# A change to a kernel

A Trainium2 kernel in Tile for eight cores. Each change is traced through the code before it is run; then its result is given, and at the end why.

## The inputs

From the reference program:

~~~python
kernel_name = 'mk_recurrent_d2_jaxref_r8_0ba7a1'
~~~

The reference program's inputs, by name, type and shape, before any split over the cores:

~~~text
L0_attn_x: bfloat16 [4, 256, 512]
L0_attn_wq: bfloat16 [512, 512]
L0_attn_wk: bfloat16 [512, 512]
L0_attn_wv: bfloat16 [512, 512]
L0_attn_wo: bfloat16 [512, 512]
L0_ffn_gate_w: bfloat16 [8, 512]
L0_ffn_gate_b: bfloat16 [8]
L0_ffn_expert_w: bfloat16 [8, 512, 512]
L0_ffn_expert_b: bfloat16 [8, 512]
L1_attn_w_qkv: bfloat16 [768, 512]
L1_attn_b_qkv: bfloat16 [768]
L1_attn_w_dense: bfloat16 [512, 512]
L1_attn_b_dense: bfloat16 [512]
L1_ffn_router_w: bfloat16 [4, 512]
L1_ffn_A: bfloat16 [4, 16, 512]
L1_ffn_B: bfloat16 [4, 512, 16]
~~~

## The kernel

This version passes the check below.

~~~python
import numpy as np
import ml_dtypes
import concourse.bass as bass
from concourse import mybir
from concourse.libnrt import (
    PhysicalAddress,
    get_dma_mask_from_physical,
    logical_to_physical_core_id,
)
F32 = mybir.dt.float32
BF = mybir.dt.bfloat16
H = mybir.dt.float16
U32 = mybir.dt.uint32
ALU = mybir.AluOpType
ACTF = mybir.ActivationFunctionType
AX = mybir.AxisListType
NEG = -1.0e30
EPS = 1e-5
def input_shard_spec():
    return {
        "L0_attn_x": (("core_a", "core_b"), None, None),
        "L0_attn_wq": ("hbm", None),
        "L0_attn_wk": ("hbm", None),
        "L0_attn_wv": ("hbm", None),
        "L1_attn_w_qkv": ("hbm", None),
        "L1_attn_b_qkv": ("hbm",),
    }
def _tables():
    p = np.arange(128)
    th = np.arange(256).astype(np.float32)
    inv = (1.0 / np.float32(1e6) ** (np.arange(0, 16, 2, dtype=np.float32) / np.float32(16))).astype(np.float32)
    fr = (th[:, None] * inv[None, :]).astype(np.float32)
    emb = np.concatenate([fr, fr], -1)
    c1, s1 = np.cos(emb), np.sin(emb)
    s1 = np.concatenate([-s1[:, :8], s1[:, 8:]], -1)
    c0, s0 = np.cos(th), np.sin(th)
    tab = np.zeros((128, 80), np.float32)
    for b in range(2):
        r = p + 128 * b
        tab[:, 3 * b], tab[:, 3 * b + 1], tab[:, 3 * b + 2] = c0[r], s0[r], -s0[r]
        tab[:, 16 + 16 * b : 32 + 16 * b] = c1[r]
        tab[:, 48 + 16 * b : 64 + 16 * b] = s1[r]
    cst = np.zeros((128, 520), np.float32)
    cst[:, 0:128] = np.eye(128)
    cst[:, 256:384] = np.where(p[None, :] > p[:, None], NEG, 0)
    cst[:, 384:512] = np.where(p[:, None] > p[None, :], NEG, 0)
    cst[:, 512:520] = np.arange(8)[None, :]
    return tab, cst.astype(ml_dtypes.bfloat16)
def _pair_target(arm):
    me = arm.logical
    rank = me % 8
    dst = me - rank + (rank ^ 1)
    ps, pd = _phys(arm, me), _phys(arm, dst)
    return PhysicalAddress.from_phys(pd), get_dma_mask_from_physical(ps, pd)
def _phys(arm, logical):
    return logical_to_physical_core_id(logical, arm.node_id_4, trn_type="TRN2")
def _to_zero(arm, rank):
    me = arm.logical - arm.logical % 8 + rank
    ps, pd = _phys(arm, me), _phys(arm, arm.logical - arm.logical % 8)
    return PhysicalAddress.from_phys(pd), get_dma_mask_from_physical(ps, pd)
def kernel(tc, ins, outs):
    nc = tc.nc
    v, s, g, te, sy = nc.vector, nc.scalar, nc.gpsimd, nc.tensor, nc.sync
    tab_np, cst_np = _tables()
    tab_d = nc.inline_tensor(tab_np, name="tab_d")
    cst_d = nc.inline_tensor(cst_np, name="cst_d")
    idh_d = nc.inline_tensor(np.eye(128, dtype=np.float16), name="idh_d")
    x = ins["L0_attn_x"]
    out = outs[0]
    groups = [list(range(8))]
    ENG = mybir.EngineType
    with (
        tc.sbuf_pool(name="one", bufs=1) as one,
        tc.sbuf_pool(name="wk", bufs=2) as wk,
        tc.psum_pool(name="psA", bufs=7) as psA,
        tc.psum_pool(name="psB", bufs=1) as psB,
    ):
        xt = [one.tile([128, 512], BF, name=f"x{b}") for b in range(2)]
        sy.dma_start(out=xt[0][:], in_=x[0, 0:128, :])
        s.dma_start(out=xt[1][:], in_=x[0, 128:256, :])
        half = s.partition_id() % 2
        xo_ = one.tile([128, 512], BF, name="xown")
        s.dma_start(out=xo_[:], in_=x[0, bass.ds(half * 128, 128), :])
        cst = one.tile([128, 520], BF, name="cst")
        idh = one.tile([128, 128], H, name="idh")
        sy.dma_start(out=idh[:], in_=idh_d[:, :])
        warm = one.tile([128, 1], F32, name="warm")
        g.memset(warm[:], 0.0)
        s.activation(warm[:], warm[:], ACTF.Tanh)
        tab = one.tile([128, 80], F32, name="tab")
        s.dma_start(out=tab[:], in_=tab_d[:, :])
        s.dma_start(out=cst[:], in_=cst_d[:, :])
        def wT(name, src, rows):
            t = one.tile([128, 4, rows], BF, name=name)
            sy.dma_start_transpose(out=t[:], in_=src)
            return t
        def wN(name, src):
            n = src.shape[0] // 128
            t = one.tile([128, n, 512], BF, name=name)
            sy.dma_start(out=t[:], in_=src.rearrange("(o p) c -> p o c", p=128))
            return t
        gw = one.tile([12, 512], BF, name="gw")
        gb = one.tile([128, 8], BF, name="gb")
        eb = one.tile([8, 512], BF, name="eb")
        bq = one.tile([1, 384], BF, name="bq")
        bd = one.tile([1, 512], BF, name="bd")
        bn = one.tile([128, 4, 4, 16], BF, name="bn")
        s.dma_start(out=gw[0:8, :], in_=ins["L0_ffn_gate_w"][:, :])
        s.dma_start(out=gw[8:12, :], in_=ins["L1_ffn_router_w"][:, :])
        s.dma_start(out=gb[:], in_=ins["L0_ffn_gate_b"][:].unsqueeze(0).to_broadcast([128, 8]))
        wkT = wT("wkT", ins["L0_attn_wk"][:, :], 256)
        wqT = wT("wqT", ins["L0_attn_wq"][:, :], 256)
        wvT = wT("wvT", ins["L0_attn_wv"][:, :], 256)
        ewT = []
        for e in range(8):
            ewT.append(wT(f"ewT{e}", ins["L0_ffn_expert_w"][e, :, :], 512))
            if e == 0:
                sy.dma_start(out=eb[:], in_=ins["L0_ffn_expert_b"][:, :])
        woT = wT("woT", ins["L0_attn_wo"][:, :], 512)
        wqkvT = wT("wqkvT", ins["L1_attn_w_qkv"][:, :], 384)
        aT = wT("aT", ins["L1_ffn_A"][:, :, :].flatten_outer_dims(), 64)
        sy.dma_start(out=bq[:], in_=ins["L1_attn_b_qkv"][:].unsqueeze(0))
        wdn = wN("wdn", ins["L1_attn_w_dense"][:, :])
        sy.dma_start(out=bd[:], in_=ins["L1_attn_b_dense"][:].unsqueeze(0))
        for e in range(4):
            sy.dma_start(out=bn[:, :, e, :], in_=ins["L1_ffn_B"][e, :, :].rearrange("(o p) r -> p o r", p=128))
        idb = cst[:, 0:128]
        triS2, triS, triT = cst[:, 128:384], cst[:, 256:384], cst[:, 384:512]
        ms = tc.manual_schedule(engines={ENG.PE, ENG.DVE, ENG.Activation, ENG.Pool})
        ms.__enter__()
        onesb = one.tile([128, 128], BF, name="onesb")
        g.memset(onesb[:], 1.0)
        kpads, qpads = [], []
        for i, val in enumerate((-4.0, -16.0)):
            kp = one.tile([128, 2, 16, 32], H, name=f"kp{i}")
            qp = one.tile([128, 2, 16, 32], H, name=f"qp{i}")
            kpads.append(kp)
            qpads.append(qp)
        ev = [one.tile([128, 7, 256], BF, name=f"ev{i}") for i in range(2)]
        def pads(i):
            g.memset(kpads[i][:], 0.0)
            g.memset(kpads[i][:, :, :, 16:17], (-4.0, -16.0)[i])
            g.memset(qpads[i][:], 0.0)
        pads(0)
        mhalf = one.tile([128, 1], F32, name="mhalf")
        v.memset(mhalf[:], -0.5)
        def rstd(mv, name):
            rs = one.tile([128, 1], F32, name="rs" + name)
            ve = wk.tile([128, 1], F32, name="ve")
            v.tensor_scalar(ve[:], mv[:, 1:2], EPS, None, op0=ALU.add)
            g.tensor_tensor(rs[:], ve[:], mhalf[:], op=ALU.pow)
            return rs
        def layernorm(src, name):
            st = wk.tile([128, 6], F32, name="st")
            mv = one.tile([128, 2], F32, name="mv" + name)
            v.bn_stats(st[:], src)
            v.bn_aggr(mv[:], st[:])
            return mv, rstd(mv, name)
        def normed(src, mv, rs, name):
            xn = one.tile([128, 512], H, name="xn" + name)
            v.tensor_scalar(xn[:], src, mv[:, 0:1], rs[:], op0=ALU.subtract, op1=ALU.mult)
            return xn
        def transpose4(dst, src, copy):
            ps = psA.tile([128, 4, 128], H, name="psa")
            for c in range(4):
                te.transpose(ps[:, c, :], src[:, c * 128 : (c + 1) * 128], idh[:])
            copy(dst, ps[:])
        def vcopy(d, a):
            v.tensor_copy(d, a)
        def scopy(d, a):
            s.activation(d, a, ACTF.Copy)
        xnT = one.tile([128, 4, 2, 128], H, name="xnT")
        mv_a, rs_a = layernorm(xt[0][:], "00")
        st1 = wk.tile([128, 6], F32, name="st")
        v.bn_stats(st1[:], xt[1][:])
        xn_a = normed(xt[0][:], mv_a, rs_a, "00")
        mv_b = one.tile([128, 2], F32, name="mv01")
        v.bn_aggr(mv_b[:], st1[:])
        rs_b = rstd(mv_b, "01")
        transpose4(xnT[:, :, 0, :], xn_a[:], vcopy)
        xn_b = normed(xt[1][:], mv_b, rs_b, "01")
        transpose4(xnT[:, :, 1, :], xn_b[:], vcopy)
        va0 = one.tile([128, 2, 16, 17], H, name="va0")
        g.memset(va0[:, :, :, 16:17], 1.0)
        va1 = one.tile([128, 2, 4, 17], H, name="va1")
        g.memset(va1[:, :, :, 16:17], 1.0)
        iota8 = one.tile([128, 8], F32, name="iota8")
        g.tensor_copy(iota8[:], cst[:, 512:520])
        for t in ev:
            g.memset(t[:], 0.0)
        def proj(w, b):
            ps = psA.tile([128, 256], F32, name="psa")
            for c in range(4):
                te.matmul(ps[:], lhsT=xnT[:, c, b, :], rhs=w[:, c, :], start=c == 0, stop=c == 3)
            return ps
        def rope0(ps, b, pad, between):
            pv = ps[:].rearrange("p (h n t) -> p h n t", n=8, t=2)
            a = wk.tile([128, 16, 8, 2], F32, name="ra")
            s.activation(a[:], pv, ACTF.Copy, scale=tab[:, 3 * b : 3 * b + 1])
            o = pad[:, b, :, 0:16].rearrange("p h (n t) -> p h n t", t=2)
            v.scalar_tensor_tensor(o[:, :, :, 0], pv[:, :, :, 1], tab[:, 3 * b + 2 : 3 * b + 3], a[:, :, :, 0], op0=ALU.mult, op1=ALU.add)
            between()
            v.scalar_tensor_tensor(o[:, :, :, 1], pv[:, :, :, 0], tab[:, 3 * b + 1 : 3 * b + 2], a[:, :, :, 1], op0=ALU.mult, op1=ALU.add)
            between()
        def turn(dst, pad, b, scale, copy):
            ps = psA.tile([128, 4, 128], H, name="psa")
            for c in range(4):
                te.transpose(ps[:, c, :], pad[:, b, 4 * c : 4 * c + 4, :].rearrange("p h r -> p (h r)"), idh[:])
            if copy is s:
                s.activation(dst[:, :, b, :], ps[:], ACTF.Copy, scale=scale)
            else:
                v.tensor_scalar(dst[:, :, b, :], ps[:], scale, None, op0=ALU.mult)
        gT = one.tile([128, 4, 12], BF, name="gT")
        xTo = one.tile([128, 4, 128], BF, name="xTo")
        def top(lg):
            m8 = wk.tile([128, 8], F32, name="m8")
            i8 = wk.tile([128, 8], U32, name="i8")
            f8 = wk.tile([128, 8], F32, name="f8")
            v.max(m8[:], lg)
            yield
            v.max_index(i8[:], m8[:], lg)
            yield
            v.tensor_copy(f8[:], i8[:])
            yield
            tops.append((m8, f8))
        tops = []
        oh = one.tile([128, 8], BF, name="oh")
        psls = []
        def gate_steps():
            st = wk.tile([128, 6], F32, name="st")
            mv0 = one.tile([128, 2], F32, name="mvown")
            v.bn_stats(st[:], xo_[:])
            yield
            v.bn_aggr(mv0[:], st[:])
            yield
            rs0 = rstd(mv0, "own")
            yield
            psl = psls[0]
            t8 = wk.tile([128, 8], F32, name="t8")
            v.tensor_scalar(t8[:], psl[:, 1, :], mv0[:, 0:1], None, op0=ALU.mult)
            yield
            lg = wk.tile([128, 8], F32, name="lg")
            v.tensor_tensor(lg[:], psl[:, 0, :], t8[:], op=ALU.subtract)
            yield
            v.scalar_tensor_tensor(lg[:], lg[:], rs0[:], gb[:], op0=ALU.mult, op1=ALU.add)
            yield
            yield from top(lg[:])
            v.tensor_scalar(oh[:], iota8[:], tops[0][1][:, 0:1], None, op0=ALU.is_equal)
            yield
        gate = gate_steps()
        def gstep():
            next(gate, 0)
        def nop():
            pass
        kT0 = one.tile([128, 4, 2, 128], H, name="kT0")
        qT0 = one.tile([128, 4, 2, 128], H, name="qT0")
        pk0 = proj(wkT, 0)
        rope0(pk0, 0, kpads[0], nop)
        pq0 = proj(wqT, 0)
        rope0(pq0, 0, qpads[0], nop)
        psg = psB.tile([128, 4, 12], BF, name="psb")
        for c in range(4):
            te.transpose(psg[:, c, :], gw[:, c * 128 : (c + 1) * 128], cst[0:12, 0:12])
        scopy(gT[:], psg[:])
        turn(kT0, kpads[0], 0, 1.0, s)
        pk1 = proj(wkT, 1)
        psx = psB.tile([128, 4, 128], BF, name="psb")
        for c in range(4):
            te.transpose(psx[:, c, :], xo_[:, c * 128 : (c + 1) * 128], idb)
        turn(qT0, qpads[0], 0, 0.25, v)
        rope0(pk1, 1, kpads[0], nop)
        scopy(xTo[:], psx[:])
        pq1 = proj(wqT, 1)
        for _ in range(3):
            gstep()
        psl = psB.tile([128, 2, 8], F32, name="psb")
        psls.append(psl)
        for c in range(4):
            te.matmul(psl[:, 1, :], lhsT=onesb[:], rhs=gT[:, c, 0:8], start=c == 0, stop=c == 3)
        for c in range(4):
            te.matmul(psl[:, 0, :], lhsT=xTo[:, c, :], rhs=gT[:, c, 0:8], start=c == 0, stop=c == 3, skip_group_check=True)
        rope0(pq1, 1, qpads[0], gstep)
        def vproj():
            ps = psB.tile([128, 2, 256], F32, name="psb")
            for b in range(2):
                for c in range(4):
                    te.matmul(ps[:, b, :], lhsT=xnT[:, c, b, :], rhs=wvT[:, c, :], start=c == 0, stop=c == 3, skip_group_check=True)
            scopy(va0[:, :, :, 0:16], ps[:].rearrange("p b (h d) -> p b h d", d=16))
        rows = [slice(32 * i, 32 * i + 32) for i in range(4)]
        class attention:
            def __init__(self, name, kT, qT, qpad, scale, va_of):
                self.kT, self.qT, self.qpad, self.scale, self.va = kT, qT, qpad, scale, va_of
                self.ctx = one.tile([128, 2, 256], H, name="ctx" + name)
                self.ctxT = one.tile([128, 2, 2, 128], H, name="ctxT" + name)
                self.qTm = one.tile([128, 4, 2, 128], H, name="qTm" + name)
                self.p0, self.p1 = [None] * 4, {}
            def quad(self, n=4):
                return [psA.tile([128, 2, 2, 128], F32, name="psa") for _ in range(n)]
            def mask(self, ps, tri, part):
                for gg in range(len(ps)):
                    d = ps[gg][:].rearrange("p a b k -> p (a b) k") if part is None else ps[gg][:, :, part, :]
                    te.matmul(d, lhsT=idb, rhs=tri.unsqueeze(1).to_broadcast([128, d.shape[1], 128]), start=True, stop=False, skip_group_check=True)
            def pre(self):
                self.ps0 = self.quad()
                self.mask(self.ps0, triS, None)
            def s_b0(self, f, mid):
                ps = self.ps0
                for c in range(4):
                    for gg in range(4):
                        te.matmul(ps[gg][:, c // 2, c % 2, :], lhsT=self.qT[rows[gg], c, 0, :], rhs=self.kT[rows[gg], c, 0, :], start=False, stop=True, skip_group_check=True)
                mid()
                qp = self.qpad[:, 0, :, 16].rearrange("p (c g) -> p c g", g=4)
                for gg in range(4):
                    v.tensor_reduce(qp[:, :, gg], ps[gg][:].rearrange("p a b k -> p (a b) k"), axis=AX.X, op=ALU.max)
                    f(0)
            def s_b1(self, x):
                ps = self.quad()
                self.mask(ps, triS, 1)
                for cc in range(2):
                    for gg in range(4):
                        te.matmul(ps[gg][:, cc, :, :], lhsT=self.qT[rows[gg], 2 * x + cc, 1, :], rhs=self.kT[rows[gg], 2 * x + cc, :, :], start=False, stop=True, skip_group_check=True)
                qp = self.qpad[:, 1, 8 * x : 8 * x + 8, 16].rearrange("p (c g) -> p c g", g=4)
                for gg in range(4):
                    v.tensor_reduce(qp[:, :, gg], ps[gg][:].rearrange("p c b k -> p c (b k)"), axis=AX.X, op=ALU.max)
            def m_t(self, b, c0, c1):
                pm = psB.tile([128, c1 - c0, 128], H, name="psb")
                for c in range(c0, c1):
                    te.transpose(pm[:, c - c0, :], self.qpad[:, b, 4 * c : 4 * c + 4, :].rearrange("p h r -> p (h r)"), idh[:])
                s.activation(self.qTm[:, c0:c1, b, :], pm[:], ACTF.Copy, scale=self.scale)
            def t_b0(self):
                ps = self.quad()
                self.mask(ps, triT, None)
                for c in range(4):
                    for gg in range(4):
                        te.matmul(ps[gg][:, c // 2, c % 2, :], lhsT=self.kT[rows[gg], c, 0, :], rhs=self.qTm[rows[gg], c, 0, :], start=False, stop=True, skip_group_check=True)
                for gg in range(4):
                    pt = wk.tile([128, 4, 128], H, name=f"p0{gg}")
                    s.activation(pt[:], ps[gg][:].rearrange("p a b k -> p (a b) k"), ACTF.Exp)
                    self.p0[gg] = pt
            def t_b1(self, x):
                ps = self.quad()
                self.mask(ps, triT, 1)
                for cc in range(2):
                    for kb in range(2):
                        for gg in range(4):
                            te.matmul(ps[gg][:, cc, kb, :], lhsT=self.kT[rows[gg], 2 * x + cc, kb, :], rhs=self.qTm[rows[gg], 2 * x + cc, 1, :], start=False, stop=True, skip_group_check=True)
                for gg in range(4):
                    pt = wk.tile([128, 2, 2, 128], H, name=f"p1{gg}")
                    s.activation(pt[:], ps[gg][:], ACTF.Exp)
                    self.p1[x, gg] = pt
            def norm(self, po, b, h0, n):
                rec = wk.tile([128, 16], F32, name="rec")
                v.reciprocal(rec[:, 0:n], po[:, 0:n, 16])
                v.tensor_tensor(self.ctx[:, b, 16 * h0 : 16 * (h0 + n)].rearrange("p (h d) -> p h d", d=16), po[:, 0:n, 0:16], rec[:, 0:n].unsqueeze(2).to_broadcast([128, n, 16]), op=ALU.mult)
            def pv_b0(self):
                po = psA.tile([128, 16, 17], F32, name="psa")
                for gg in range(4):
                    for c in range(4):
                        te.matmul(po[:, 4 * c + gg, :], lhsT=self.p0[gg][:, c, :], rhs=self.va(0, 4 * c + gg), start=True, stop=True, skip_group_check=True)
                self.norm(po, 0, 0, 16)
            def pv_b1(self, x):
                po = psA.tile([128, 8, 17], F32, name="psa")
                for gg in range(4):
                    for cc in range(2):
                        hl = 4 * cc + gg
                        for kb in range(2):
                            te.matmul(po[:, hl, :], lhsT=self.p1[x, gg][:, cc, kb, :], rhs=self.va(kb, 8 * x + hl), start=kb == 0, stop=kb == 1, skip_group_check=True)
                self.norm(po, 1, 8 * x, 8)
            def ctx_t(self, b):
                pc = psB.tile([128, 2, 128], H, name="psb")
                for x in range(2):
                    te.transpose(pc[:, x, :], self.ctx[:, b, x * 128 : (x + 1) * 128], idh[:])
                scopy(self.ctxT[:, b, :, :], pc[:])
            def run(self, f, mid, scale):
                self.s_b0(f, mid)
                self.s_b1(0)
                f(1)
                self.m_t(0, 0, 4)
                self.t_b0()
                f(2)
                self.s_b1(1)
                f(3)
                self.m_t(1, 0, 2)
                self.t_b1(0)
                self.pv_b0()
                f(4)
                self.m_t(1, 2, 4)
                self.t_b1(1)
                f(5)
                self.pv_b1(0)
                self.ctx_t(0)
                f(6)
                self.pv_b1(1)
                f(7)
                self.ctx_t(1)
                return self.ctxT
        ohT = one.tile([8, 128], BF, name="ohT")
        ohB = one.tile([128, 8, 128], H, name="ohB")
        xe = one.tile([128, 8, 4, 128], H, name="xe")
        psy = psA.tile([128, 512], F32, name="psa")
        hg = g.partition_id() % 2
        def moe_steps():
            pso = psB.tile([8, 128], BF, name="psb")
            te.transpose(pso[:], oh[:], idb)
            scopy(ohT[:], pso[:])
            for i in range(2):
                psd = psB.tile([128, 4, 128], F32, name="psb")
                for e in range(4):
                    te.matmul(psd[:, e, :], lhsT=oh[:, 4 * i + e : 4 * i + e + 1].to_broadcast([128, 128]), rhs=idb, start=True, stop=True, skip_group_check=True)
                scopy(ohB[:, 4 * i : 4 * i + 4, :], psd[:])
                for e in range(4 * i, 4 * i + 4):
                    g.tensor_tensor(xe[:, e, :, :].unsqueeze(2), xnT[:, :, bass.ds(hg, 1), :], ohB[:, e, :].unsqueeze(1).unsqueeze(1).to_broadcast([128, 4, 1, 128]), op=ALU.mult)
                yield
            te.matmul(psy[:], lhsT=ohT[:], rhs=eb[:], start=True, stop=False)
            for e in range(8):
                for c in range(4):
                    te.matmul(psy[:], lhsT=xe[:, e, c, :], rhs=ewT[e][:, c, :], start=False, stop=(e == 7 and c == 3))
                    yield
        def flipw(dst, src, n, cc):
            ps = psA.tile([128, n, 128], BF, name="psa")
            for ob in range(n):
                te.transpose(ps[:, ob, :], src[:, ob, cc * 128 : (cc + 1) * 128], idb)
            scopy(dst[:, cc, :], ps[:].rearrange("p n o -> p (n o)"))
        wdT = one.tile([128, 4, 512], BF, name="wdT")
        bT = one.tile([64, 512], BF, name="bT")
        moe = moe_steps()
        def fill(n):
            for _ in range(n):
                if next(moe, 0) == 0:
                    break
        def fill0(i):
            fill((0, 2, 3, 5, 6, 6, 4, 3)[i])
        def mid0():
            turn(kT0, kpads[0], 1, 1.0, s)
            turn(qT0, qpads[0], 1, 0.25, s)
            for _ in range(8):
                gstep()
            fill(2)
            vproj()
        att0 = attention("0", kT0, qT0, qpads[0], 0.25, lambda b, h: va0[:, b, h, :])
        att0.pre()
        cT0 = att0.run(fill0, mid0, 0.25)
        def silu_u(ps, name):
            th = wk.tile([128, 512], F32, name="th")
            s.activation(th[:], ps, ACTF.Tanh, scale=0.5)
            u = wk.tile([128, 512], F32, name="u")
            v.scalar_tensor_tensor(u[:], th[:], 1.0, ps, op0=ALU.add, op1=ALU.mult)
            return u
        cF = [one.tile([128, 4, 128], H, name=f"cF{i}") for i in range(2)]
        xF = one.tile([128, 2, 4, 128], H, name="xF")
        g.tensor_copy(ev[0][0:1, 0, 0:1], woT[0:1, 0, 0:1])
        g.tensor_copy(ev[0][0:1, 0, 1:2], wqkvT[0:1, 0, 0:1])
        g.tensor_copy(ev[0][0:1, 0, 2:3], aT[0:1, 0, 0:1])
        cc_cm = tc.collective(replica_groups=groups, shared_outs=[cF[0][:], cF[1][:], xF[:], ev[0][:], ev[1][:]], sems=5)
        coll = cc_cm.__enter__()
        pads(1)
        def swap(k, dst_of, src_of, own_src_of):
            sem = coll.sems[k]
            for arm in tc.SwitchCoreId([ENG.Pool], n=512):
                pa, mask = _pair_target(arm)
                h = (arm.logical % 8) & 1
                coll.remote_dma(dst_of(h), src_of(1 - h), remote_sem=sem, pid=pa.pnc, routing_id=pa.rid, dma_engine_mask=mask)
                g.tensor_copy(dst_of(h), own_src_of(h))
                coll.wait_inc(sem, bin(mask).count("1"), acquire=[dst_of(1 - h)])
        swap(0, lambda h: cF[0][:, 2 * h : 2 * h + 2, :], lambda b: cT0[:, b, :, :], lambda b: cT0[:, b, :, :])
        fill(40)
        u0 = silu_u(psy[:], "0")
        pss = [psA.tile([128, 256], F32, name="psa") for _ in range(2)]
        for hh in range(2):
            for c in range(4):
                te.matmul(pss[hh][:], lhsT=cF[0][:, c, :], rhs=woT[:, c, 256 * hh : 256 * hh + 256], start=c == 0, stop=c == 3)
        def gate_w(u, ps, hh):
            w = wk.tile([128, 256], F32, name="w")
            v.scalar_tensor_tensor(w[:], u[:, 256 * hh : 256 * hh + 256], 0.5, ps, op0=ALU.mult, op1=ALU.mult)
            return w
        x1 = one.tile([128, 512], F32, name="x1")
        st2 = wk.tile([128, 2, 6], F32, name="st2")
        w = [None, None]
        w[0] = gate_w(u0, pss[0][:], 0)
        w[1] = gate_w(u0, pss[1][:], 1)
        for hh in range(2):
            cs = slice(256 * hh, 256 * hh + 256)
            v.tensor_tensor(x1[:, cs], w[hh][:], xo_[:, cs], op=ALU.add)
        for hh in range(2):
            v.bn_stats(st2[:, hh, :], x1[:, 256 * hh : 256 * hh + 256])
        mv1 = one.tile([128, 2], F32, name="mv1")
        v.bn_aggr(mv1[:], st2[:])
        rs1 = rstd(mv1, "1")
        xn1 = normed(x1[:], mv1, rs1, "1")
        psb_ = psA.tile([64, 512], BF, name="psa")
        for ob in range(4):
            te.transpose(psb_[:, ob * 128 : (ob + 1) * 128], bn[:, ob, :, :].rearrange("p e r -> p (e r)"), idb)
        scopy(bT[:], psb_[:])
        for cc in range(4):
            flipw(wdT, wdn, 4, cc)
        pq = []
        for b in range(2):
            ps = psA.tile([128, 4, 6, 16], F32, name="psa")
            te.matmul(ps[:].rearrange("p k m d -> p (k m d)"), lhsT=onesb[0:1, :], rhs=bq[:], start=True, stop=False)
            pq.append(ps)
        xn1T = one.tile([128, 4, 128], H, name="xn1T")
        transpose4(xn1T[:], xn1[:], vcopy)
        swap(1, lambda h: xF[:, h, :, :], lambda b: xn1T[:], lambda b: xn1T[:])
        psr = psB.tile([128, 2, 64], F32, name="psb")
        for c in range(4):
            te.matmul(psr[:, 0, :], lhsT=xn1T[:, c, :], rhs=aT[:, c, :], start=c == 0, stop=c == 3)
        for c in range(4):
            te.matmul(psr[:, 1, 0:4], lhsT=xn1T[:, c, :], rhs=gT[:, c, 8:12], start=c == 0, stop=c == 3)
        lg4 = one.tile([128, 8], F32, name="lg4")
        g.memset(lg4[:], -3.0e38)
        v.tensor_copy(lg4[:, 0:4], psr[:, 1, 0:4])
        for _ in top(lg4[:]):
            pass
        m8, f8 = tops[1]
        df = wk.tile([128, 4], F32, name="df")
        v.tensor_tensor(df[:, 0:1], m8[:, 1:2], m8[:, 0:1], op=ALU.subtract)
        s.activation(df[:, 1:2], df[:, 0:1], ACTF.Exp)
        v.tensor_scalar(df[:, 2:3], df[:, 1:2], 1.0, None, op0=ALU.add)
        v.reciprocal(df[:, 3:4], df[:, 2:3])
        g4 = wk.tile([128, 2, 4], F32, name="g4")
        v.tensor_scalar(df[:, 2:3], df[:, 3:4], 4.0, None, op0=ALU.mult)
        v.tensor_scalar(g4[:, 0, :], iota8[:, 0:4], f8[:, 1:2], df[:, 1:2], op0=ALU.is_equal, op1=ALU.mult)
        v.scalar_tensor_tensor(g4[:, 1, :], iota8[:, 0:4], f8[:, 0:1], g4[:, 0, :], op0=ALU.is_equal, op1=ALU.add)
        v.tensor_scalar(g4[:, 0, :], g4[:, 1, :], df[:, 2:3], None, op0=ALU.mult)
        mid = wk.tile([128, 4, 16], BF, name="mid")
        v.tensor_tensor(mid[:], psr[:, 0, :].rearrange("p (e r) -> p e r", e=4), g4[:, 0, :].unsqueeze(2).to_broadcast([128, 4, 16]), op=ALU.mult)
        midT = wk.tile([64, 128], BF, name="midT")
        def lora_steps():
            psm = psB.tile([64, 128], BF, name="psb")
            te.transpose(psm[:], mid[:].rearrange("p e r -> p (e r)"), idb)
            scopy(midT[:], psm[:])
            yield
            te.matmul(psd1[:], lhsT=midT[:], rhs=bT[:], start=True, stop=True)
            yield
        psd1 = psA.tile([128, 512], F32, name="psa")
        kT1 = one.tile([128, 4, 2, 128], H, name="kT1")
        qT1 = one.tile([128, 4, 2, 128], H, name="qT1")
        att1 = attention("1", kT1, qT1, qpads[1], 1.0 / 16, lambda b, h: va1[:, b, h // 4, :])
        att1.pre()
        for b in range(2):
            pf = pq[b][:].rearrange("p k m d -> p (k m d)")
            for c in range(4):
                te.matmul(pf, lhsT=xF[:, b, c, :], rhs=wqkvT[:, c, :], start=False, stop=c == 3)
        def rope1(b):
            ps = pq[b]
            c16, s16 = tab[:, 16 + 16 * b : 32 + 16 * b], tab[:, 48 + 16 * b : 64 + 16 * b]
            def bc(a, n):
                return a.unsqueeze(1).unsqueeze(1).to_broadcast([128, 4, 5, n])
            t1 = wk.tile([128, 4, 5, 16], H, name="r1")
            t2 = wk.tile([128, 4, 5, 16], H, name="r2")
            v.tensor_tensor(t1[:], ps[:, :, 0:5, :], bc(c16, 16), op=ALU.mult)
            v.tensor_tensor(t2[:, :, :, 0:8], ps[:, :, 0:5, 8:16], bc(s16[:, 0:8], 8), op=ALU.mult)
            v.tensor_tensor(t2[:, :, :, 8:16], ps[:, :, 0:5, 0:8], bc(s16[:, 8:16], 8), op=ALU.mult)
            g.tensor_tensor(
                kpads[1][:, b, :, :].rearrange("p (k i) d -> p k i d", k=4)[:, :, :, 0:16],
                t1[:, :, 4:5, :].to_broadcast([128, 4, 4, 16]), t2[:, :, 4:5, :].to_broadcast([128, 4, 4, 16]), op=ALU.add)
            v.tensor_tensor(qpads[1][:, b, :, :].rearrange("p (k i) d -> p k i d", k=4)[:, :, :, 0:16], t1[:, :, 0:4, :], t2[:, :, 0:4, :], op=ALU.add)
            s.activation(va1[:, b, :, 0:16], ps[:, :, 5, :], ACTF.Copy)
        rope1(0)
        turn(qT1, qpads[1], 0, 1.0 / 16, v)
        turn(kT1, kpads[1], 0, 1.0, s)
        rope1(1)
        def mid1():
            turn(qT1, qpads[1], 1, 1.0 / 16, s)
            turn(kT1, kpads[1], 1, 1.0, s)
        lora = lora_steps()
        def fill1(i):
            if 0 < i < 3:
                next(lora, 0)
        cT1 = att1.run(fill1, mid1, 1.0 / 16)
        swap(2, lambda h: cF[1][:, 2 * h : 2 * h + 2, :], lambda b: cT1[:, b, :, :], lambda b: cT1[:, b, :, :])
        u1 = silu_u(psd1[:], "1")
        pss1 = [psA.tile([128, 256], F32, name="psa") for _ in range(2)]
        for hh in range(2):
            te.matmul(pss1[hh][:], lhsT=onesb[0:1, :], rhs=bd[:, 256 * hh : 256 * hh + 256], start=True, stop=False)
        for hh in range(2):
            for c in range(4):
                te.matmul(pss1[hh][:], lhsT=cF[1][:, c, :], rhs=wdT[:, c, 256 * hh : 256 * hh + 256], start=False, stop=c == 3)
        for hh in range(2):
            cs = slice(256 * hh, 256 * hh + 256)
            xo = one.tile([128, 256], BF, name=f"xo{hh}")
            wh = gate_w(u1, pss1[hh][:], hh)
            v.tensor_tensor(xo[:], wh[:], x1[:, cs], op=ALU.add)
            for arm in tc.SwitchCoreId([ENG.Pool], n=512):
                rank = arm.logical % 8
                if rank == 0:
                    total = sum(bin(_to_zero(arm, r)[1]).count("1") for r in range(1, 8))
                    coll.wait_inc(coll.sems[3 + hh], total, acquire=[ev[hh][:]])
                else:
                    pa, mask = _to_zero(arm, rank)
                    coll.remote_dma(ev[hh][:, rank - 1, :], xo[:], remote_sem=coll.sems[3 + hh], pid=pa.pnc, routing_id=pa.rid, dma_engine_mask=mask)
            flat = out[:, :, :].rearrange("b (h p) f -> p (b h) f", p=128)
            sy.dma_start(out=flat[:, 0, cs], in_=xo[:])
            (sy, s)[hh].dma_start(out=flat[:, 1:8, cs], in_=ev[hh][:])
        ms.__exit__(None, None, None)
        cc_cm.__exit__(None, None, None)
~~~

## The check

Each version is built for the chip and then run in the instruction-level simulator with its race detector on. The run must end, and the outputs must be finite and agree with the reference within bounds. A version can fail by a data race, a semaphore race, a deadlock, NaN or inf, wrong values, a read of memory that it has not written, or a refusal by the build. The simulator fills memory that was never written with NaN and refuses most reads of bytes that still belong to an earlier tile. Tile gives a tile its slot at its first write; tiles of one tag take their slots in the order in which the code first writes them, while other ready work may be reordered; a deadlock over slots is found when the kernel is built.

## Change 1, to the kernel above

~~~diff
--- before.py
+++ after.py
@@ -224,7 +224,8 @@
             yield
             tops.append((m8, f8))
         tops = []
-        oh = one.tile([128, 8], BF, name="oh")
+        oh = one.tile([128, 8], F32, name="oh")
+        ohb = one.tile([128, 8], BF, name="ohb")
         psls = []
         def gate_steps():
             st = wk.tile([128, 6], F32, name="st")
@@ -246,6 +247,7 @@
             yield
             yield from top(lg[:])
             v.tensor_scalar(oh[:], iota8[:], tops[0][1][:, 0:1], None, op0=ALU.is_equal)
+            g.tensor_copy(ohb[:], oh[:])
             yield
         gate = gate_steps()
         def gstep():
@@ -394,28 +396,28 @@
                 f(7)
                 self.ctx_t(1)
                 return self.ctxT
+        xnTo = one.tile([128, 4, 1, 128], H, name="xnTo")
+        hg = g.partition_id() % 2
+        g.tensor_copy(xnTo[:], xnT[:, :, bass.ds(hg, 1), :])
         ohT = one.tile([8, 128], BF, name="ohT")
-        ohB = one.tile([128, 8, 128], H, name="ohB")
-        xe = one.tile([128, 8, 4, 128], H, name="xe")
-        psy = psA.tile([128, 512], F32, name="psa")
-        hg = g.partition_id() % 2
+        yacc = one.tile([128, 512], F32, name="yacc")
         def moe_steps():
+            for e in range(8):
+                ps = psA.tile([128, 512], F32, name="psa")
+                for c in range(4):
+                    te.matmul(ps[:], lhsT=xnTo[:, c, 0, :], rhs=ewT[e][:, c, :], start=c == 0, stop=c == 3)
+                    if c == 3:
+                        ye = wk.tile([128, 512], F32, name="ye")
+                        s.activation(ye[:], ps[:], ACTF.Copy, scale=oh[:, e : e + 1])
+                        (v if e == 7 else g).tensor_tensor(yacc[:], yacc[:], ye[:], op=ALU.add)
+                    yield
+        def moe_bias():
             pso = psB.tile([8, 128], BF, name="psb")
-            te.transpose(pso[:], oh[:], idb)
+            te.transpose(pso[:], ohb[:], idb)
             scopy(ohT[:], pso[:])
-            for i in range(2):
-                psd = psB.tile([128, 4, 128], F32, name="psb")
-                for e in range(4):
-                    te.matmul(psd[:, e, :], lhsT=oh[:, 4 * i + e : 4 * i + e + 1].to_broadcast([128, 128]), rhs=idb, start=True, stop=True, skip_group_check=True)
-                scopy(ohB[:, 4 * i : 4 * i + 4, :], psd[:])
-                for e in range(4 * i, 4 * i + 4):
-                    g.tensor_tensor(xe[:, e, :, :].unsqueeze(2), xnT[:, :, bass.ds(hg, 1), :], ohB[:, e, :].unsqueeze(1).unsqueeze(1).to_broadcast([128, 4, 1, 128]), op=ALU.mult)
-                yield
-            te.matmul(psy[:], lhsT=ohT[:], rhs=eb[:], start=True, stop=False)
-            for e in range(8):
-                for c in range(4):
-                    te.matmul(psy[:], lhsT=xe[:, e, c, :], rhs=ewT[e][:, c, :], start=False, stop=(e == 7 and c == 3))
-                    yield
+            ps = psA.tile([128, 512], F32, name="psa")
+            te.matmul(ps[:], lhsT=ohT[:], rhs=eb[:], start=True, stop=True)
+            scopy(yacc[:], ps[:])
         def flipw(dst, src, n, cc):
             ps = psA.tile([128, n, 128], BF, name="psa")
             for ob in range(n):
@@ -429,14 +431,17 @@
                 if next(moe, 0) == 0:
                     break
         def fill0(i):
-            fill((0, 2, 3, 5, 6, 6, 4, 3)[i])
+            if i == 1:
+                vproj()
+                moe_bias()
+            fill((0, 4, 4, 4, 4, 4, 2, 2)[i])
         def mid0():
             turn(kT0, kpads[0], 1, 1.0, s)
-            turn(qT0, qpads[0], 1, 0.25, s)
             for _ in range(8):
                 gstep()
-            fill(2)
-            vproj()
+            fill(4)
+            turn(qT0, qpads[0], 1, 0.25, s)
+            fill(4)
         att0 = attention("0", kT0, qT0, qpads[0], 0.25, lambda b, h: va0[:, b, h, :])
         att0.pre()
         cT0 = att0.run(fill0, mid0, 0.25)
@@ -464,7 +469,7 @@
                 coll.wait_inc(sem, bin(mask).count("1"), acquire=[dst_of(1 - h)])
         swap(0, lambda h: cF[0][:, 2 * h : 2 * h + 2, :], lambda b: cT0[:, b, :, :], lambda b: cT0[:, b, :, :])
         fill(40)
-        u0 = silu_u(psy[:], "0")
+        u0 = silu_u(yacc[:], "0")
         pss = [psA.tile([128, 256], F32, name="psa") for _ in range(2)]
         for hh in range(2):
             for c in range(4):
~~~

### Trace

1. Hunks in order.
 - `oh` becomes F32, and a BF copy `ohb` is added (pool `one`).
 - The gate's last step gains `g.tensor_copy(ohb[:], oh[:])` on Pool.
 - `ohB`, `xe` and `psy` go. `xnTo` [128,4,1,128] H and `yacc` [128,512] F32 come, both in `one`.
 - `moe_steps` now takes one `psa` bank per expert, scales it through ACT into `ye` (tag `ye`, 2 slots) and adds it into `yacc`. `moe_bias` is a separate function that writes `yacc` by `scopy`.
 - `fill0` calls `vproj()` and `moe_bias()` at i == 1, with new counts (0,4,4,4,4,4,2,2).
 - `mid0` runs `fill(4)` before and after the turn of `qT0`, and loses `vproj()`.
 - `silu_u` reads `yacc` in place of `psy`.

2. Operands of the gate. `oh[:, e : e + 1]` is a [128,1] F32 SBUF scale of an ACTIVATE reading PSUM `ps` [128,512] F32, one bank of 2 KiB. The Trainium skill's ScalarE page allows a per-partition pointer scale. `ohb` is SBUF to SBUF on Pool, so no PSUM is touched. The transpose of `ohb` (BF) with `idb` into `pso` (BF) keeps the earlier dtypes. Legal.

3. Is `oh` written before the first expert reads it? `gate_steps` yields at bn_stats, bn_aggr, rstd, t8, lg, the scalar_tensor_tensor, then three times in `top`, then after `oh`: ten trips, and the tenth holds both the `oh` write and the `ohb` copy. The calls made are 3 from `for _ in range(3)`, 2 from `rope0(pq1, 1, qpads[0], gstep)` and 8 in `mid0`, so 13 in all. The tenth comes inside `mid0`'s loop, before `fill(4)`. Both one-hots have a writer in time.

4. `xnTo`. Its copy `g.tensor_copy(xnTo[:], xnT[:, :, bass.ds(hg, 1), :])` stands after both `transpose4` calls into `xnT`. Source and destination are each [128,4,1,128], and `hg` is 0 or 1. `lhsT=xnTo[:, c, 0, :]` is [128,128] H, `rhs=ewT[e][:, c, :]` is [128,512] BF; the removed matmul had the same pair of dtypes through `xe`. The bytes are defined.

5. Who writes `yacc` first? `one.tile` allocates only; no memset of `yacc` is in the diff or in the printed kernel. Its writers are the adds in `moe_steps` and `scopy(yacc[:], ps[:])` in `moe_bias`. The add is `tensor_tensor(yacc[:], yacc[:], ye[:], op=ALU.add)`, which reads `yacc` as well. So the question is whether `moe_bias` precedes the first add.

6. Trace the calls. `att0.pre()` issues the masks. `att0.run(fill0, mid0, 0.25)` begins with `self.s_b0(f, mid)`: 16 score matmuls, then `mid()`, then four reductions each followed by `f(0)`. Only after that come `self.s_b1(0)` and `f(1)`. `moe_bias()` is guarded by `if i == 1`, so it runs at `f(1)`, later than all of `mid0`.

7. `mid0` by hand. `turn(kT0, ...)`, eight `gstep()`, then `fill(4)`. Trip 1: e=0, c=0, matmul, yield. Trips 2 and 3: c=1 and c=2. Trip 4: c=3, the matmul with stop, then `ye` is made, `(v if e == 7 else g)` picks Pool, and the add reads `yacc` and writes it, then yields. The yielded value is None, so `next(moe, 0) == 0` is false and no trip is cut short. So expert 0's add is issued in the first `fill(4)`. After `turn(qT0, ...)` the second `fill(4)` issues expert 1's add. `f(0)` does `fill(0)`. Then `f(1)` calls `vproj()` and `moe_bias()`.

8. Could the scheduler put the bias copy first? In program order the read of `yacc` comes before the `scopy`, and dependency tracking makes that later overwrite a write after read, ordered behind the add. The adds sit inside `tc.manual_schedule` naming Pool and Activation, and nothing makes the add depend on `moe_bias`. So the first access of `yacc` is a read of bytes with no writer, on every schedule. In the simulator those bytes are NaN.

9. What would follow if the read were let through? Add 0 gives NaN, add 1 gives NaN, then `scopy(yacc[:], ps[:])` overwrites all 512 columns with the bias. Experts 2 to 7 are added after it. The NaN would vanish, and every token routed to expert 0 or 1 would lose its product: finite wrong values. This comes later than the read itself.

10. Trip total: 8 in `mid0`, then 4·5 at f(1) to f(5), 2 at f(6), 2 at f(7) make 32, which is 8 experts by 4. Expert 7's group starts at f(6) and ends at f(7), and its bank stays open across `pv_b1(1)`. `fill(40)` finds nothing left but the end, and `silu_u(yacc[:], "0")` is ordered after the DVE add of e=7.

11. PSUM tags. During `mid0` the four `ps0` banks are live, with a turn's bank and one expert bank: six of seven. The turn of `qT0` falls between whole experts. In `t_b0` a quad takes four, and no expert is open at that point. `psy` no longer holds a bank. `psb` has one slot: `vproj`'s `ps` is evacuated by `scopy`, then `pso` likewise, then `m_t`. No cycle appears.

12. The moved `vproj()`. `va0` columns 0:16 are first read in `pv_b0`, which comes after f(1) to f(3), so the write still precedes it. Space: about 10 KiB leaves with `ohB` and `xe`, about 7 KiB comes with `yacc`, two `ye` slots and `xnTo`; growth is negative.

13. Weighing. The slots, operands, gate order and `va0` hold up. The certain fault is the add of expert 0, and after it expert 1, reading `yacc` before `moe_bias` has written it. That read of never-written memory is met first on every schedule. NaN on the way and the lost experts are consequences behind it. The forecast is failure by a read of unwritten memory.

Verdict before the run: it reads memory that it has not written, or goes out of bounds (chance of passing: 2 in 100).

### Result

The version read memory that it had not written, or went out of bounds.

~~~text
concourse.bass_interp.WorkerFailure: Worker process crashed during simulation: 1 (exit code 1), 2 (exit code 1), 3 (exit code 1), 4 (exit code 1), 5 (exit code 1), 6 (exit code 1), 7 (exit code 1), 8 (exit code 1)
Worker 1 raised RuntimeError: Attempt to read data for sbuf tensor yacc_317 (id: 74) accessed memory that's uninitialized
(The other workers' errors are in this exception's `raised`, and on stderr.)
~~~

## Trying a fix

Step 7 found it: the uninitialized `yacc_317` is `yacc`, read by expert 0's add in `mid0`'s first `fill(4)`, while the guard `if i == 1` delays `moe_bias()`. The bias must be written before that add, yet after the gate's tenth step, so it belongs between them.

~~~diff
--- before.py
+++ after.py
@@ -434,5 +434,4 @@
             if i == 1:
                 vproj()
-                moe_bias()
             fill((0, 4, 4, 4, 4, 4, 2, 2)[i])
         def mid0():
@@ -440,4 +439,5 @@
             for _ in range(8):
                 gstep()
+            moe_bias()
             fill(4)
             turn(qT0, qpads[0], 1, 0.25, s)
~~~

The copy into `yacc` now precedes all eight adds and no later copy erases them. `ohb` is ready, and `psl` has had its last reader, so `pso` can take the single `psb` slot. Four score banks leave three `psa` slots for the turn, the bias and an expert; each is released by ACT or DVE without needing later PE work. The 32 trips are unchanged. A fault hidden behind the early crash remains the main risk, and a small one. Chance of passing: 90 in 100.

The patched version passed the check.

The run confirms that `yacc` has a writer before its first read and that the outputs agree with the reference; the patched version was not run on a chip. The patch cures the fault and gives up the bias's place at `f(1)`. "The bias must be written before that add" is too strong: any first write that covers `yacc` with zero or with one of the terms would do, if every other term, the bias included, is then added and not copied. Expert 0's product written without a read is one such mend.

## Why change 1 failed

This read of never-written SBUF is refused: the check names such a read as a failure, and the code gives the order. Before the change, `moe_steps` itself issued the bias matmul with `start=True` ahead of every expert, so no call order could part them.

A chip would be harmed too (not run): by the code, the late `scopy` would replace what experts 0 and 1 had left, so tokens routed to them would lose their product.

The trace in hindsight. The forecast was right, by the right cause. Steps 5 to 7 decided it. The second fault of step 9, the bias overwriting experts 0 and 1, is absent from the patched version too, because its `scopy` comes before all eight adds. The patched version keeps `xnTo`, `ohb`, the moved `vproj()` and the fill counts, so its pass supports steps 2 to 4 and 10 to 12 for the simulator, with the bias's tiles now taken in `mid0`. No step rested on left-out lines.

To carry over. When a change turns a PSUM accumulation into an SBUF accumulator updated by `acc = acc + term` from several call sites, trace which access of the accumulator comes first and check that it writes without reading, and that no later plain copy overwrites terms already added.
